# Inverse real DFT of the layer 1 attention: half-range cosine and sine products with mirroring on the Vector engine, and the Nyquist term added there per token

A Trainium2 kernel in raw Bass, reviewed for correctness before it was run.

## The reference

~~~python
import numpy as np
import jax
import jax.numpy as jnp
def _softmax(x, axis=-1):
    return jax.nn.softmax(x, axis=axis)
def _gelu(x):
    return jax.nn.gelu(x, approximate=True)
def _silu(x):
    return jax.nn.silu(x)
def _sigmoid(x):
    return jax.nn.sigmoid(x)
def _layernorm(x, axis=-1, eps=1e-05):
    m = jnp.mean(x, axis=axis, keepdims=True)
    v = jnp.var(x, axis=axis, keepdims=True)
    return (x - m) / jnp.sqrt(v + eps)
def _scatter_add(tgt, idx, src, axis=0):
    return tgt.at[idx].add(src)
def _segment_sum(src, seg, n):
    return jax.ops.segment_sum(src, seg, n)
kernel_name = 'mk_recurrent_d2_jaxref_r4_41cfc6'
def setup_inputs(seed: int=0):
    np.random.seed(seed)
    _w = jnp.asarray
    def _L0_attn_setup():
        import jax, jax.numpy as jnp
        import numpy as np
        NUM_HEADS = 16
        WINDOW = 64
        def _rel_pos_bias(rel_bias, window):
            coords = jnp.arange(window)
            rel = coords[:, None] - coords[None, :] + (window - 1)
            bias = rel_bias[rel]
            return jnp.transpose(bias, (2, 0, 1))
        key = jax.random.key(seed)
        ks = jax.random.split(key, 5)
        B, S, D = (8, 1024, 256)
        x = jax.random.normal(ks[0], (B, S, D), dtype=jnp.float32)
        qkv_w = jax.random.normal(ks[1], (D, 3 * D), dtype=jnp.float32) * (1.0 / np.sqrt(D))
        qkv_b = jnp.zeros((3 * D,), dtype=jnp.float32)
        proj_w = jax.random.normal(ks[2], (D, D), dtype=jnp.float32) * (1.0 / np.sqrt(D))
        proj_b = jnp.zeros((D,), dtype=jnp.float32)
        rel_bias = jax.random.normal(ks[3], (2 * WINDOW - 1, NUM_HEADS), dtype=jnp.float32) * 0.02
        return {'x': x, 'qkv_w': qkv_w, 'qkv_b': qkv_b, 'proj_w': proj_w, 'proj_b': proj_b, 'rel_bias': rel_bias}
    _L0_attn_in = _L0_attn_setup()
    def _L0_ffn_setup():
        import math
        import jax, jax.numpy as jnp
        import numpy as np
        CAPACITY_FACTOR = 1.25
        key = jax.random.key(seed)
        ks = jax.random.split(key, 5)
        B, S, H, F, E = (4, 1024, 256, 256, 32)
        scale_in = 1.0 / math.sqrt(H)
        scale_mid = 1.0 / math.sqrt(F)
        return {'x': jax.random.normal(ks[0], (B, S, H), dtype=jnp.float32), 'w_router': jax.random.normal(ks[1], (H, E), dtype=jnp.float32) * scale_in, 'w_gate': jax.random.normal(ks[2], (E, H, F), dtype=jnp.float32) * scale_in, 'w_up': jax.random.normal(ks[3], (E, H, F), dtype=jnp.float32) * scale_in, 'w_down': jax.random.normal(ks[4], (E, F, H), dtype=jnp.float32) * scale_mid}
    _L0_ffn_in = _L0_ffn_setup()
    def _L1_attn_setup():
        import jax, jax.numpy as jnp
        import numpy as np
        EPS = 1e-08
        def unit_projection(x):
            f = jnp.fft.fft(x)
            f = f / (jnp.abs(f) + EPS)
            return jnp.fft.ifft(f).real
        def bind(a, b):
            return jnp.fft.ifft(jnp.fft.fft(a) * jnp.fft.fft(b)).real
        def unbind(s, a):
            return jnp.fft.ifft(jnp.fft.fft(s) * jnp.conj(jnp.fft.fft(a))).real
        key = jax.random.key(seed)
        B, S, D = (4, 1024, 256)
        ks = jax.random.split(key, 7)
        scale = 1.0 / np.sqrt(D)
        x = jax.random.normal(ks[0], (B, S, D), dtype=jnp.float32)
        Wq = jax.random.uniform(ks[1], (D, D), jnp.float32, -scale, scale)
        bq = jax.random.uniform(ks[2], (D,), jnp.float32, -scale, scale)
        Wk = jax.random.uniform(ks[3], (D, D), jnp.float32, -scale, scale)
        bk = jax.random.uniform(ks[4], (D,), jnp.float32, -scale, scale)
        Wv = jax.random.uniform(ks[5], (D, D), jnp.float32, -scale, scale)
        bv = jax.random.uniform(ks[6], (D,), jnp.float32, -scale, scale)
        return {'x': x, 'Wq': Wq, 'bq': bq, 'Wk': Wk, 'bk': bk, 'Wv': Wv, 'bv': bv}
    _L1_attn_in = _L1_attn_setup()
    def _L1_ffn_setup():
        import jax, jax.numpy as jnp
        import numpy as np
        N_EMBED = 256
        FFN_HIDDEN = 1024
        NUM_EXPERTS = 8
        TOP_K = 2
        key = jax.random.key(seed)
        ks = jax.random.split(key, 8)
        d, f, E = (N_EMBED, FFN_HIDDEN, NUM_EXPERTS)
        s_d = 1.0 / np.sqrt(d)
        s_f = 1.0 / np.sqrt(f)
        return {'x': jax.random.normal(ks[0], (2, 512, d), dtype=jnp.float32), 'Wg': jax.random.uniform(ks[1], (d, E), jnp.float32, -s_d, s_d), 'bg': jax.random.uniform(ks[2], (E,), jnp.float32, -s_d, s_d), 'W1': jax.random.uniform(ks[3], (E, d, f), jnp.float32, -s_d, s_d), 'b1': jax.random.uniform(ks[4], (E, f), jnp.float32, -s_d, s_d), 'W2': jax.random.uniform(ks[5], (E, f, d), jnp.float32, -s_f, s_f), 'b2': jax.random.uniform(ks[6], (E, d), jnp.float32, -s_f, s_f)}
    _L1_ffn_in = _L1_ffn_setup()
    _d = {'L0_attn_x': _L0_attn_in['x'], 'L0_attn_qkv_w': _L0_attn_in['qkv_w'], 'L0_attn_qkv_b': _L0_attn_in['qkv_b'], 'L0_attn_proj_w': _L0_attn_in['proj_w'], 'L0_attn_proj_b': _L0_attn_in['proj_b'], 'L0_attn_rel_bias': _L0_attn_in['rel_bias'], 'L0_ffn_w_router': _L0_ffn_in['w_router'], 'L0_ffn_w_gate': _L0_ffn_in['w_gate'], 'L0_ffn_w_up': _L0_ffn_in['w_up'], 'L0_ffn_w_down': _L0_ffn_in['w_down'], 'L1_attn_Wq': _L1_attn_in['Wq'], 'L1_attn_bq': _L1_attn_in['bq'], 'L1_attn_Wk': _L1_attn_in['Wk'], 'L1_attn_bk': _L1_attn_in['bk'], 'L1_attn_Wv': _L1_attn_in['Wv'], 'L1_attn_bv': _L1_attn_in['bv'], 'L1_ffn_Wg': _L1_ffn_in['Wg'], 'L1_ffn_bg': _L1_ffn_in['bg'], 'L1_ffn_W1': _L1_ffn_in['W1'], 'L1_ffn_b1': _L1_ffn_in['b1'], 'L1_ffn_W2': _L1_ffn_in['W2'], 'L1_ffn_b2': _L1_ffn_in['b2']}
    _x0 = _d['L0_attn_x']
    _d['L0_attn_x'] = jax.random.normal(jax.random.fold_in(jax.random.key(seed), 1), (4, 1024, 256), dtype=_x0.dtype)
    del _x0
    return _d
def reference(L0_attn_x, L0_attn_qkv_w, L0_attn_qkv_b, L0_attn_proj_w, L0_attn_proj_b, L0_attn_rel_bias, L0_ffn_w_router, L0_ffn_w_gate, L0_ffn_w_up, L0_ffn_w_down, L1_attn_Wq, L1_attn_bq, L1_attn_Wk, L1_attn_bk, L1_attn_Wv, L1_attn_bv, L1_ffn_Wg, L1_ffn_bg, L1_ffn_W1, L1_ffn_b1, L1_ffn_W2, L1_ffn_b2):
    def _L0_attn_ref(x, qkv_w, qkv_b, proj_w, proj_b, rel_bias):
        import jax, jax.numpy as jnp
        import numpy as np
        NUM_HEADS = 16
        WINDOW = 64
        def _rel_pos_bias(rel_bias, window):
            coords = jnp.arange(window)
            rel = coords[:, None] - coords[None, :] + (window - 1)
            bias = rel_bias[rel]
            return jnp.transpose(bias, (2, 0, 1))
        B, S, D = x.shape
        H, W = (NUM_HEADS, WINDOW)
        hd = D // H
        nW = S // W
        scale = 1.0 / np.sqrt(hd)
        xw = x.reshape(B, nW, W, D)
        qkv = xw @ qkv_w + qkv_b
        qkv = qkv.reshape(B, nW, W, 3, H, hd)
        q, k, v = (qkv[..., 0, :, :], qkv[..., 1, :, :], qkv[..., 2, :, :])
        attn = jnp.einsum('bnqhd,bnkhd->bnhqk', q, k) * scale
        attn = attn + _rel_pos_bias(rel_bias, W)[None, None]
        attn = jax.nn.softmax(attn, axis=-1)
        out = jnp.einsum('bnhqk,bnkhd->bnqhd', attn, v)
        out = out.reshape(B, S, D)
        return out @ proj_w + proj_b
    def _L0_ffn_ref(x, w_router, w_gate, w_up, w_down):
        import math
        import jax, jax.numpy as jnp
        import numpy as np
        CAPACITY_FACTOR = 1.25
        B, S, H = x.shape
        E = w_gate.shape[0]
        T = B * S
        C = int(math.ceil(CAPACITY_FACTOR * T / E))
        xt = x.reshape(T, H)
        logits = xt @ w_router
        probs = jax.nn.softmax(logits, axis=-1)
        top1 = jnp.argmax(probs, axis=-1)
        gate = jnp.take_along_axis(probs, top1[:, None], axis=1)[:, 0]
        onehot = jax.nn.one_hot(top1, E, dtype=jnp.int32)
        pos = jnp.cumsum(onehot, axis=0)[jnp.arange(T), top1] - 1
        accepted = pos < C
        slot = jnp.where(accepted, top1 * C + pos, E * C)
        buf = jnp.zeros((E * C + 1, H), dtype=x.dtype).at[slot].set(xt)
        buf = buf[:E * C].reshape(E, C, H)
        g = jnp.einsum('ech,ehf->ecf', buf, w_gate)
        u = jnp.einsum('ech,ehf->ecf', buf, w_up)
        y = jnp.einsum('ecf,efh->ech', jax.nn.silu(g) * u, w_down)
        out_tok = y.reshape(E * C, H)[jnp.clip(slot, 0, E * C - 1)]
        out_tok = jnp.where(accepted[:, None], out_tok * gate[:, None], 0.0)
        return (xt + out_tok).reshape(B, S, H)
    def _L1_attn_ref(x, Wq, bq, Wk, bk, Wv, bv):
        import jax, jax.numpy as jnp
        import numpy as np
        EPS = 1e-08
        def unit_projection(x):
            f = jnp.fft.fft(x)
            f = f / (jnp.abs(f) + EPS)
            return jnp.fft.ifft(f).real
        def bind(a, b):
            return jnp.fft.ifft(jnp.fft.fft(a) * jnp.fft.fft(b)).real
        def unbind(s, a):
            return jnp.fft.ifft(jnp.fft.fft(s) * jnp.conj(jnp.fft.fft(a))).real
        query = unit_projection(jnp.einsum('bsd,ed->bse', x, Wq) + bq)
        keys = unit_projection(jnp.einsum('bsd,ed->bse', x, Wk) + bk)
        values = unit_projection(jnp.einsum('bsd,ed->bse', x, Wv) + bv)
        x_k = bind(keys, values)
        s = jnp.cumsum(x_k, axis=1)
        out = unbind(s, query)
        return out
    def _L1_ffn_ref(x, Wg, bg, W1, b1, W2, b2):
        import jax, jax.numpy as jnp
        import numpy as np
        N_EMBED = 256
        FFN_HIDDEN = 1024
        NUM_EXPERTS = 8
        TOP_K = 2
        gate_scores = jax.nn.softmax(x @ Wg + bg, axis=-1)
        topk_scores, topk_idx = jax.lax.top_k(gate_scores, TOP_K)
        topk_scores = topk_scores / (jnp.sum(topk_scores, axis=-1, keepdims=True) + 1e-08)
        onehot = jax.nn.one_hot(topk_idx, NUM_EXPERTS, dtype=x.dtype)
        combine_w = jnp.einsum('bsk,bske->bse', topk_scores, onehot)
        output = jnp.zeros_like(x)
        for e in range(NUM_EXPERTS):
            h = jax.nn.gelu(x @ W1[e] + b1[e])
            y = h @ W2[e] + b2[e]
            output = output + y * combine_w[..., e:e + 1]
        return output
    x = L0_attn_x
    xn = _layernorm(x, axis=-1)
    s = _L0_attn_ref(xn, L0_attn_qkv_w, L0_attn_qkv_b, L0_attn_proj_w, L0_attn_proj_b, L0_attn_rel_bias)
    g = _silu(_L0_ffn_ref(xn, L0_ffn_w_router, L0_ffn_w_gate, L0_ffn_w_up, L0_ffn_w_down))
    x = x + s * g
    xn = _layernorm(x, axis=-1)
    s = _L1_attn_ref(xn, L1_attn_Wq, L1_attn_bq, L1_attn_Wk, L1_attn_bk, L1_attn_Wv, L1_attn_bv)
    g = _silu(_L1_ffn_ref(xn, L1_ffn_Wg, L1_ffn_bg, L1_ffn_W1, L1_ffn_b1, L1_ffn_W2, L1_ffn_b2))
    x = x + s * g
    return x
_drawn_inputs = setup_inputs
def setup_inputs(seed=0):
    import zlib
    import numpy as np
    out = dict(_drawn_inputs(seed))
    spreads = {'L0_attn_qkv_b': (0.0, 0.1), 'L0_attn_proj_b': (0.0, 0.1)}
    factors = {'L0_attn_rel_bias': 8.0,
     'L1_attn_bq': 2.953,
     'L1_attn_bk': 4.019,
     'L1_attn_bv': 3.942,
     'L1_ffn_b1': 5.128,
     'L1_ffn_b2': 3.621}
    for name, (base, spread) in spreads.items():
        noise = np.random.default_rng([zlib.crc32(name.encode()), seed]).standard_normal(out[name].shape)
        drawn = base * np.exp(spread * noise) if base else spread * noise
        out[name] = jnp.asarray(drawn.astype(out[name].dtype))
    for name, factor in factors.items():
        out[name] = (out[name] * factor).astype(out[name].dtype)
    return out
~~~

## The kernel before

This version passed the check below.

Parts that the change does not touch are left out, as marked.

~~~python
import numpy as np
import concourse.bass as bass
from concourse import mybir
F32 = mybir.dt.float32
I32 = mybir.dt.int32
ALU = mybir.AluOpType
ACT = mybir.ActivationFunctionType
AX = mybir.AxisListType
P = 128
BATCH, SEQ, D = 4, 1024, 256
T = BATCH * SEQ
NT = T // P
KD = D // P
LN_EPS = 1e-5
HEADS, WIN = 16, 64
HD = D // HEADS
PAIRS = HEADS // 2
E0, F0 = 32, 256
CAP = -(-5 * T // (4 * E0))
SLOTS0 = E0 * CAP
E1, F1, TOPK = 8, 1024, 2
PAIR_SLOTS, SINGLE_SLOTS = T * TOPK // (2 * P), E1
SLOT_TILES = [2] * PAIR_SLOTS + [1] * SINGLE_SLOTS
SLOT_AT = [sum(SLOT_TILES[:n]) for n in range(len(SLOT_TILES))]
NSLOT = len(SLOT_TILES)
TILES1 = sum(SLOT_TILES)
SLOTS1 = TILES1 * P
assert (T * TOPK + E1 * (P - 1)) // P <= TILES1
KF1, WEXP = F1 // P, KD * F1 + F1 // P * D + F1 // P + D
UNIT_EPS, TOPK_EPS = 1e-8, 1e-8
CONST_COLS = {}
def constants():
    p = np.arange(P)
    parts = [
        ("ident", np.eye(P)),
        ("before", (p[:, None] < p[None, :])),
        ("upto", (p[:, None] <= p[None, :])),
        ("ones", np.ones((P, P))),
        ("head_scale", np.stack([(p // HD % 2 == e) * HD ** -0.5 for e in range(2)], 1)),
        ("iota0", np.tile(np.arange(E0), (P, 1))),
        ("iota0_low", np.tile(np.arange(E0) - E0, (P, 1))),
        ("iota1_low", np.tile(np.arange(E1) - E1, (P, 1))),
        ("result_row", (np.arange(TOPK * NT) * P)[None, :] + p[:, None] + 1),
        ("row_no", np.tile(np.arange(P), (P, 1))),
        ("slot_start", np.tile(np.array(SLOT_AT) * P, (P, 1))),
    ]
    at = 0
    for name, a in parts:
        CONST_COLS[name] = (at, at + a.shape[1])
        at += a.shape[1]
    const = np.concatenate([a for _, a in parts], 1).astype(np.float32)
    n, f = np.arange(D), np.arange(P)
    ang = 2 * np.pi * (np.outer(n, f) % D) / D
    alt = (-1.0) ** n
    dft = np.concatenate([np.cos(ang), -np.sin(ang), alt[:, None]], 1)
    dft[:, P] = 0.0
    w = np.where(f == 0, 1.0, 2.0)[:, None] / D
    inv_im = -w * np.sin(ang.T)
    inv_im[0] = alt / D
    inv = np.stack([w * np.cos(ang.T), inv_im], 1)
    return const, dft.astype(np.float32), inv.astype(np.float32)
CONSTS = constants()
class Waits:
    def __init__(self, engine):
        self.engine, self.seen = engine, {}
    def wait_ge(self, sem, value):
        if self.seen.get(sem, 0) < value:
            self.engine.wait_ge(sem, value)
            self.seen[sem] = value
class Count:
    def __init__(self):
        self.n = 0
# ... lines 73 to 78 left out
class Banks:
    def __init__(self):
        self.fills, self.frees, self.use = [0] * 8, [0] * 8, {}
    def take(self, item, bank, frees=1):
        before = self.frees[bank]
        self.fills[bank] += 1
        self.frees[bank] += frees
        self.use[item] = Use(bank, before, self.fills[bank], self.frees[bank])
GT = 4 * CAP // P
GROUP = 4
UNITS, UW, UT, SR, PR0, STEPS = NT // 2, 4, 2 * P, 2, 3, 2 * NT
FIRST_TILES = 8
FIRST_EXPERT_STEP = 7
DVE_BUSY_STEP = 50
QUARTERS = NT // 4
def schedule0(banks):
    plan, turns = [], {"misc": 0, "gu": 0}
    def bank_of(kind):
# ... lines 97 to 235 left out
CH = 2 * P
CHUNKS, PER_BATCH = T // CH, SEQ // CH
QQ, KK, VV = 0, 1, 2
HR, FIRST_H_BANK = 3, 2
WR = 3
XR = 3
YR = 6
ROWS_AT_ONCE = 8
ROW_GROUPS = [(k, t) for t in range(0, NT, ROWS_AT_ONCE) for k in range(TOPK)]
XS_AT = CHUNKS + 3
def schedule1(banks):
    plan, turns = [], {"spectra": 0}
    def add(what, *at):
        item = (what, *at)
        plan.append(item)
        if what == "spectra":
            for n in (KK, VV, QQ):
                turns["spectra"] += 1
                banks.take(("spectra", at[0], n), turns["spectra"] % 2)
        elif what == "nyq_count":
            banks.take(("nyq_upto",), 2)
            banks.take(("nyq_total",), 3)
        elif what == "route1_count":
            banks.take(("before1",), 4)
            banks.take(("total1",), 5)
        elif what == "nyq_turn":
            banks.take(item, 6)
        elif what in ("rows_of", "inverse"):
            banks.take(item, 7)
        elif what == "xg_turn":
            banks.take(item, 6)
        elif what == "w1":
            if at[0] == 0:
                for c in range(HR):
                    banks.take((*item, c), FIRST_H_BANK + c)
        elif what == "w2":
            banks.take(item, 5)
    add("layer1_first")
    add("spectra", 0)
    add("route1_scores")
    add("spectra", 1)
    add("nyq_count")
    add("route1_choose")
    add("magnitudes", 0)
    add("nyq_running")
    add("route1_count")
    add("route1_slots")
    for n in range(WR):
        add("load_weights", n)
    add("rows_of")
    for n in range(2):
        add("load_rows1", n)
    add("nyq_turn")
    add("spectra", 2)
    add("bind", 0)
    add("magnitudes", 1)
    add("route1_rest")
    add("xg_turn", 0)
    for n in range(NSLOT):
        ch = n + 1
        if n + 2 < NSLOT:
            add("load_rows1", n + 2)
        add("w1", n)
        if n + 1 < NSLOT:
            add("xg_turn", n + 1)
        if ch + 2 < CHUNKS:
            add("spectra", ch + 2)
        if ch < CHUNKS:
            add("bind", ch)
        add("w2", n)
        if ch + 1 < CHUNKS:
            add("magnitudes", ch + 1)
        if ch - 1 < CHUNKS:
            add("inverse", ch - 1)
        add("y1_out", n)
        if n + WR < NSLOT:
# ... lines 312 to 316 left out
def build(nc, a, out):
# ... lines 318 to 326 left out
    def dram(name, shape):
        return nc.dram_tensor(name, shape, F32, kind="Internal").ap()
    signal = nc.alloc_semaphore
    PS = nc.alloc_psum_tensor("PS", [P, 8, 512], F32)
# ... lines 331 to 347 left out
    C = {n: const[:, lo:hi] for n, (lo, hi) in CONST_COLS.items()}
# ... lines 349 to 360 left out
    NB = D + 1
    RN = E1 + 3
# ... lines 363 to 369 left out
    X = place("X", [P, NT, D])
    xn_base = top[0]
    XN = place("XN", [P, NT, D])
    after_xn = top[0]
    XT = place("XT", [P, NT // 2, KD, 2 * P])
    s_base = top[0]
    S = place("S", [P, NT, D])
# ... lines 377 to 404 left out
    KB = place("KB", [P, KD, UW, 4, WIN])
    VW = 2 * HD + 1
    VB = place("VB", [P, 2, 2, PAIRS, 2, VW])
# ... lines 408 to 411 left out
    PT = place("PT", [P, 2, KD, 4, P])
    after_pt = top[0]
    inv_sum = place("inv_sum", [P, KD, 4, 2])
    O = place("O", [P, 2, PAIRS, HD])
    OT = place("OT", [P, 2, P])
# ... lines 417 to 458 left out
    tile_f = place("tile_f", [P, TOPK, NT])
    in_tile = place("in_tile", [P, TOPK, NT])
    hot_tile = place("hot_tile", [P, 2, ROWS_AT_ONCE, TILES1])
    hot_row = place("hot_row", [P, 2, ROWS_AT_ONCE, P])
    row_v = place("row_v", [P, TILES1])
    row_empty = place("row_empty", [P, TILES1])
    row_token = place("row_token", [P, TILES1])
    assert top[0] <= work
    top[0] = work
    Wf = place("Wf", [P, 3, KD, NB])
    assert top[0] <= qkv_w_top
    top[0] = qkv_w_top
    inv = place("inv", [P, 2, D])
    nyq = place("nyq", [P, 3, NT])
    nyq_abs = place("nyq_abs", [P, 3, NT])
    nyq_sum = place("nyq_sum", [P, NT])
    nyq_scan = place("nyq_scan", [P, NT])
    nyq_reset = place("nyq_reset", [P, NT])
    nyq_T = place("nyq_T", [NT, P])
    Z = place("Z", [P, 3, 3, 2, CH])
    SQ = place("SQ", [P, 2, 3, 2, CH])
    MAG = place("MAG", [P, 3, 3, CH])
    PR = place("PR", [P, 2, 4, CH])
    RUN = place("RUN", [P, 2, 2, CH])
    U = place("U", [P, 2, 2, CH])
    s1 = place("s1", [P, 2, 2, D])
    KF = KF1
    top[0] = persistent_top
    WE = place("WE", [P, WR, WEXP])
    assert top[0] <= after_xn
    W1 = [WE[:, i, 0:KD * F1].rearrange("p (k n) -> p k n", k=KD) for i in range(WR)]
# ... lines 490 to 508 left out
    const_in = signal("const_in")
    x_in = [signal(f"x{q}_in") for q in range(QUARTERS)]
    table0_zeroed = signal("table0_zeroed")
    filled = signal("pool_filled")
    router0_in, qkv_w_in, attn_in = signal("router0_in"), signal("qkv_w_in"), signal("attn_in")
    router1_in, dft_in = signal("router1_in"), signal("dft_in")
    wn_in = [signal(f"wn{n}_in") for n in range(3)]
    ln_stat, ln_aggr, ln_var = signal("ln_stat"), signal("ln_aggr"), signal("ln_var")
    ln_root, ln_rstd, ln_xn = signal("ln_root"), signal("ln_rstd"), signal("ln_xn")
# ... lines 518 to 525 left out
    b_rep_done, bf_done, rn_done, wf_saved = signal("b_rep_done"), signal("bf_done"), signal("rn_done"), signal("wf_saved")
    rows_in = [signal(f"rows0_{i}_in") for i in range(2)]
    gu_in = [signal(f"gate_up{i}_in") for i in range(2)]
    dn_in = [signal(f"down{i}_in") for i in range(2)]
    tanh_done, silu0_done = signal("tanh_done"), signal("silu0_done")
    y0_copied = signal("y0_copied")
    y0_out = [signal(f"y0_{i}_out") for i in range(2)]
    got_in = [signal(f"got0_{i}_in") for i in range(2)]
    mixed0, gated0, scaled0, x1_ready = signal("mixed0"), signal("gated0"), signal("scaled0"), signal("x1_ready")
    x1_saved, xn_saved = signal("x1_saved"), signal("xn_saved")
    def wait_layer0_end(w):
        u = use["proj", NT - 1]
        w.wait_ge(free[u.bank], u.emptied)
        for i in range(2):
            w.wait_ge(y0_out[i], 16 * E0)
    wf_in, inv_in, s1_saved = signal("wf_in"), signal("inv_in"), [signal(f"s1_{i}_saved") for i in range(2)]
    nyq_row_in = [signal(f"nyq_row{i}_in") for i in range(2)]
    nyq_step, nyq_reset_ready, nyq_sum_ready = signal("nyq_step"), signal("nyq_reset_ready"), signal("nyq_sum_ready")
    nyq_scanned, nyq_T_ready = signal("nyq_scanned"), signal("nyq_T_ready")
    centered1, exp1_ready, hot1_ready, slot1_ready = signal("centered1"), signal("exp1_ready"), signal("hot1_ready"), signal("slot1_ready")
    weight1_ready, owner_ready = signal("weight1_ready"), signal("owner_ready")
    squared, mag_ready, rooted = signal("squared"), signal("mag_ready"), signal("rooted")
    inv_step, bound_step, ran, q_scaled = signal("inv_step"), signal("bound_step"), signal("ran"), signal("q_scaled")
    unbound, summed = signal("unbound"), signal("summed")
    h_full, gelu_done = signal("h_full"), signal("gelu_done")
    rows_cut, hot_tile_found, hot_tile_ready = signal("rows_cut"), signal("hot_tile_found"), signal("hot_tile_ready")
    hot_row_ready, hot_used = signal("hot_row_ready"), signal("hot_used")
    row_step, rows_ready = signal("row_step"), signal("rows_ready")
    we_in = [signal(f"weights{i}_in") for i in range(WR)]
    xg_in = [signal(f"xg{i}_in") for i in range(XR)]
    y1_out = [signal(f"y1_{i}_out") for i in range(YR)]
    both_in = [signal(f"both{q}_in") for q in range(QUARTERS)]
    weighed, mixed1, gated1, scaled1, out_ready = (signal("weighed"), signal("mixed1"), signal("gated1"),
                                                   signal("scaled1"), signal("out_ready"))
# ... lines 560 to 568 left out
    def wait_attn1_end(w):
        for i in range(2):
            w.wait_ge(s1_saved[i], 16 * (CHUNKS // 2))
        w.wait_ge(ran, 2 * CHUNKS)
        w.wait_ge(summed, 2 * CHUNKS)
    def wait_experts_read(w):
        for n in (NSLOT - 2, NSLOT - 1):
            u = use["w2", n]
            w.wait_ge(full[u.bank], u.filled)
    def tensor(e):
        w = Waits(e)
        def fill_from(u):
            w.wait_ge(free[u.bank], u.before)
        def emptied(item):
            w.wait_ge(free[use[item].bank], use[item].emptied)
        def turn(layer, g):
            w.wait_ge(const_in, 16)
# ... lines 586 to 615 left out
        for what, *at in plan0:
# ... lines 617 to 631 left out
            elif what == "route0_count":
                flat = hot0[:, :, :].rearrange("p t e -> p (t e)")
                w.wait_ge(hot0_ready, 1)
                for i in range(2):
                    for kind, of in (("before0", "before"), ("total0", "ones")):
                        u = use[kind, i]
                        fill_from(u)
                        e.matmul(PS[:, u.bank, :], C[of], flat[:, 512 * i:512 * (i + 1)], start=True,
                                 stop=True).then_inc(full[u.bank], 1)
            elif what in ("q", "k"):
                unit, = at
# ... lines 643 to 749 left out
            elif what == "route1":
# ... lines 751 to 753 left out
                w.wait_ge(rn_done, 1)
                fill_from(u)
                for t in range(g, g + 8):
                    emptied(("turn", 1, t // 2))
# ... lines 758 to 762 left out
        for what, *at in plan1:
            if what == "spectra":
# ... lines 765 to 768 left out
                for n in (KK, VV, QQ):
                    u = use["spectra", ch, n]
                    fill_from(u)
                    for part in range(2):
                        for k in range(KD):
                            m = e.matmul(PS[:, u.bank, part * CH:(part + 1) * CH], Wf[:, n, k, part * P:(part + 1) * P],
                                         XT[:, ch, k, :], start=k == 0, stop=k == KD - 1)
                    m.then_inc(full[u.bank], 1)
            elif what == "nyq_count":
                w.wait_ge(nyq_sum_ready, 1)
                for kind, of in (("nyq_upto", "upto"), ("nyq_total", "ones")):
                    u = use[kind,]
                    fill_from(u)
                    e.matmul(PS[:, u.bank, 0:NT], C[of], nyq_sum[:, :], start=True, stop=True).then_inc(full[u.bank], 1)
            elif what == "route1_count":
                w.wait_ge(hot1_ready, 1)
                for kind, of in (("before1", "before"), ("total1", "ones")):
                    u = use[kind,]
                    fill_from(u)
                    e.matmul(PS[:, u.bank, 0:NT * E1], C[of], both1[:, :, :].rearrange("p t e -> p (t e)"), start=True,
                             stop=True).then_inc(full[u.bank], 1)
            elif what == "nyq_turn":
                u = use["nyq_turn",]
                w.wait_ge(nyq_scanned, 1)
                fill_from(u)
                e.transpose(PS[0:NT, u.bank, 0:P], nyq_scan[:, :], ident).then_inc(full[u.bank], 1)
            elif what == "rows_of":
                u = use["rows_of",]
                fill_from(u)
                for i, (k, t) in enumerate(ROW_GROUPS):
                    w.wait_ge(hot_tile_ready, i + 1)
                    w.wait_ge(hot_row_ready, i + 1)
                    for j in range(ROWS_AT_ONCE):
                        m = e.matmul(PS[:, u.bank, 0:TILES1], hot_row[:, i % 2, j, :], hot_tile[:, i % 2, j, :],
                                     start=i + j == 0, stop=(i, j) == (len(ROW_GROUPS) - 1, ROWS_AT_ONCE - 1))
                    if i + 1 < len(ROW_GROUPS):
                        m.then_inc(hot_used, 1)
                m.then_inc(full[u.bank], 1)
            elif what == "inverse":
                ch, = at
                u = use["inverse", ch]
                w.wait_ge(summed, 2 * (ch + 1))
                w.wait_ge(nyq_row_in[ch % 2], 16 * (ch // 2 + 1))
                w.wait_ge(inv_in, 16)
                fill_from(u)
                for j in range(2):
                    for part in range(2):
                        m = e.matmul(PS[:, u.bank, j * D:(j + 1) * D], U[:, ch % 2, part, j * P:(j + 1) * P],
                                     inv[:, part, :], start=part == 0, stop=part == 1)
                m.then_inc(full[u.bank], 1)
            elif what == "xg_turn":
                n, = at
                u = use["xg_turn", n]
                w.wait_ge(xg_in[n % XR], 16 * sum(SLOT_TILES[n % XR:n + 1:XR]))
                fill_from(u)
                out_v = PS[:, u.bank, :].rearrange("p (k n) -> p k n", k=KD)
                for j in range(SLOT_TILES[n]):
                    for k in range(KD):
                        m = e.transpose(out_v[:, k, j * P:(j + 1) * P], xg[:, n % XR, j, k * P:(k + 1) * P], ident)
                m.then_inc(full[u.bank], 1)
            elif what == "w1":
# ... lines 830 to 833 left out
                for c in range(KF):
                    nth = KF * n + c
                    if nth < HR:
                        fill_from(use["w1", 0, c])
                    else:
                        w.wait_ge(gelu_done, nth - HR + 1)
# ... lines 840 to 843 left out
            elif what == "w2":
                n, = at
                u = use["w2", n]
                fill_from(u)
                for j in range(SLOT_TILES[n]):
                    for c in range(KF):
# ... lines 850 to 853 left out
    def vector(e):
        w = Waits(e)
        step, nyq_n, inv_n, bind_n = Count(), Count(), Count(), Count()
        def filled_by(u):
            w.wait_ge(full[u.bank], u.filled)
        def stats_of(layer, g):
# ... lines 860 to 901 left out
        def count_before(before, totals_use, n_e, reset, nth, totals, running, pos):
# ... lines 903 to 914 left out
            routed()
            e.tensor_tensor(flat[0], flat[0], flat[2], ALU.subtract).then_inc(route, step.step())
            routed()
            for i, u in enumerate(before):
# ... lines 919 to 924 left out
        for what, *at in plan0:
# ... lines 926 to 963 left out
            elif what == "route0_get":
# ... lines 965 to 969 left out
                e.tensor_tensor(logit0[:, :, :], logit0[:, :, :], over_experts(best0[:, :], E0),
                                ALU.subtract).then_inc(centered0, 1)
            elif what == "route0_gate":
                w.wait_ge(exp0_ready, 1)
# ... lines 974 to 1019 left out
            elif what == "score":
# ... lines 1021 to 1031 left out
                if s < DVE_BUSY_STEP:
                    w.wait_ge(sc_max_done, s + 1)
                    e.tensor_tensor(by_head, by_head, sc_max[:, r, :].unsqueeze(2).to_broadcast([P, KD * 4, WIN]),
                                    ALU.subtract).then_inc(sc_sub_dve, 1)
            elif what == "pv":
                t, = at
# ... lines 1038 to 1107 left out
        for what, *at in plan1:
# ... lines 1109 to 1122 left out
            elif what == "route1_scores":
# ... lines 1124 to 1126 left out
                e.tensor_tensor(sc1[:, :, :], sc1[:, :, :], over_experts(first1[:, :], E1),
                                ALU.subtract).then_inc(centered1, 1)
                nyq_done()
                e.scalar_tensor_tensor(out=nyq_abs[:, :, :], in0=nyq[:, :, :], scalar=-1.0, in1=nyq[:, :, :], op0=ALU.mult,
# ... lines 1131 to 1157 left out
            elif what == "nyq_running":
# ... lines 1159 to 1165 left out
                w.wait_ge(nyq_reset_ready, 1)
                e.tensor_tensor_scan(nyq_scan[:, :], nyq_reset[:, :], nyq_sum[:, :], 0.0, ALU.mult, ALU.add).then_inc(
                    nyq_step, nyq_n.step())
                nyq_done()
                e.tensor_tensor(nyq_scan[:, :], nyq_scan[:, :], nyq_sum[:, :], ALU.subtract).then_inc(nyq_step, nyq_n.step())
                nyq_done()
                e.tensor_tensor(nyq_scan[:, :], PS[:, upto.bank, 0:NT], nyq_scan[:, :], ALU.add).then_inc(free[upto.bank], 1)
                w.wait_ge(free[upto.bank], upto.emptied)
                e.tensor_tensor(nyq_scan[:, :], nyq_scan[:, :], nyq[:, QQ, :], ALU.mult).then_inc(nyq_scanned, 1)
            elif what == "route1_count":
                make_reset(reset1[:, :, :])
                count_before([use["before1",]], [use["total1",]], E1, reset1[:, :, :], 2, totals1[:, :, :],
                             running1[:, :, :], tmp1[:, :, :])
            elif what == "route1_slots":
# ... lines 1180 to 1192 left out
                routed()
                e.tensor_tensor(part, part, whole, ALU.subtract).then_inc(route, step.step())
                routed()
                for i in range(2):
# ... lines 1197 to 1204 left out
                routed()
                e.tensor_tensor(rows_base[:, :, :], rows_end[:, :, :], rows_f[:, :, :], ALU.subtract).then_inc(
                    route, step.step())
                routed()
                e.tensor_tensor(rows_base[:, 1, :], rows_base[:, 1, :], rows_end[:, 0, :], ALU.subtract).then_inc(
                    route, step.step())
                e.tensor_tensor(later1[:, :, :], tmp1[:, :, :], over_tiles(whole, E1), ALU.is_ge).then_inc(
# ... lines 1212 to 1242 left out
                routed()
                e.tensor_tensor(owner_f[:, 1, :], owner_f[:, 1, :], owner_f[:, 0, :], ALU.subtract).then_inc(
                    route, step.step())
                routed()
                e.tensor_tensor(owner_f[:, 1, :], owner_f[:, 1, :], in_singles[:, :], ALU.mult).then_inc(route, step.step())
                routed()
                e.tensor_tensor(owner_f[:, 0, :], owner_f[:, 0, :], owner_f[:, 1, :], ALU.add).then_inc(route, step.step())
                routed()
                e.tensor_scalar(owner_f[:, 0, :], owner_f[:, 0, :], float(E1 - 1), None, ALU.min).then_inc(
                    route, step.step())
                routed()
                e.tensor_copy(slot_expert[:, :], owner_f[0:1, 0, :]).then_inc(owner_ready, 1)
            elif what == "nyq_turn":
                u = use["nyq_turn",]
                filled_by(u)
                e.tensor_copy(nyq_T[:, :], PS[0:NT, u.bank, 0:P]).then_inc(free[u.bank], 1)
            elif what == "rows_of":
                w.wait_ge(rows_cut, 1)
                for i, (k, t) in enumerate(ROW_GROUPS):
                    some = slice(t, t + ROWS_AT_ONCE)
                    w.wait_ge(hot_used, i - 1)
                    e.tensor_tensor(hot_tile[:, i % 2, :, :],
                                    C["row_no"][:, 0:TILES1].unsqueeze(1).to_broadcast([P, ROWS_AT_ONCE, TILES1]),
                                    tile_f[:, k, some].unsqueeze(2).to_broadcast([P, ROWS_AT_ONCE, TILES1]),
                                    ALU.is_equal).then_inc(hot_tile_found, 1)
                    e.tensor_tensor(hot_row[:, i % 2, :, :],
                                    C["row_no"].unsqueeze(1).to_broadcast([P, ROWS_AT_ONCE, P]),
                                    in_tile[:, k, some].unsqueeze(2).to_broadcast([P, ROWS_AT_ONCE, P]),
                                    ALU.is_equal).then_inc(hot_row_ready, 1)
                u = use["rows_of",]
                filled_by(u)
                e.tensor_copy(row_v[:, :], PS[:, u.bank, 0:TILES1]).then_inc(free[u.bank], 1)
                w.wait_ge(free[u.bank], u.emptied)
                e.tensor_scalar(row_empty[:, :], row_v[:, :], 0.5, None, ALU.is_lt).then_inc(row_step, 1)
                e.tensor_scalar(row_v[:, :], row_v[:, :], 1.0, None, ALU.subtract).then_inc(row_step, 1)
                w.wait_ge(row_step, 2)
                e.tensor_scalar(row_token[:, :], row_v[:, :], float(T), -float(T), ALU.is_ge, ALU.mult).then_inc(row_step, 1)
# ... lines 1280 to 1297 left out
            elif what == "bind":
# ... lines 1299 to 1326 left out
                w.wait_ge(unbound, ch - 1)
                for part, (x0, x1, op) in enumerate(((0, 1, ALU.subtract), (2, 3, ALU.add))):
                    initial = 0.0 if ch % PER_BATCH == 0 else RUN[:, 1 - i, part, CH - 1:CH]
                    w.wait_ge(bound_step, bind_n.n - 1 + part)
                    e.tensor_tensor_scan(RUN[:, i, part, :], PR[:, 0, x0, :], PR[:, 0, x1, :], initial, ALU.add,
                                         op).then_inc(ran, 1)
                w.wait_ge(ran, 2 * ch + 2)
                w.wait_ge(q_scaled, ch + 1)
                w.wait_ge(summed, 2 * ch)
                e.tensor_tensor(PR[:, 1, 0:2, :], RUN[:, i, :, :], Z[:, i3, QQ, :, :], ALU.mult)
                e.tensor_tensor(PR[:, 1, 2, :], RUN[:, i, 1, :], Z[:, i3, QQ, 0, :], ALU.mult)
                e.tensor_tensor(PR[:, 1, 3, :], RUN[:, i, 0, :], Z[:, i3, QQ, 1, :], ALU.mult).then_inc(unbound, 1)
                w.wait_ge(unbound, ch + 1)
                if ch >= 2:
                    u = use["inverse", ch - 2]
                    w.wait_ge(full[u.bank], u.filled)
                e.tensor_tensor(U[:, i, 0, :], PR[:, 1, 0, :], PR[:, 1, 1, :], ALU.add).then_inc(summed, 1)
                e.tensor_tensor(U[:, i, 1, :], PR[:, 1, 2, :], PR[:, 1, 3, :], ALU.subtract).then_inc(summed, 1)
            elif what == "w2":
                n, = at
                u, tiles = use["w2", n], SLOT_TILES[n]
                filled_by(u)
                w.wait_ge(we_in[n % WR], 16 * (n // WR + 1))
                if n < YR:
                    wait_rows_known(w)
                else:
                    w.wait_ge(y1_out[n % YR], 16 * sum(SLOT_TILES[n % YR:n:YR]))
                e.tensor_tensor(y1[:, n % YR, 0:tiles, :], PS[:, u.bank, 0:tiles * D].rearrange("p (j d) -> p j d", d=D),
                                b2[n % WR].unsqueeze(1).to_broadcast([P, tiles, D]), ALU.add).then_inc(free[u.bank], 1)
            elif what == "last":
                for q in range(QUARTERS):
# ... lines 1358 to 1369 left out
    def scalar(e):
        w = Waits(e)
        def filled_by(u):
            w.wait_ge(full[u.bank], u.filled)
        for what, *at in plan0:
# ... lines 1375 to 1378 left out
            elif what == "turn":
                layer, g = at
                for pair in range(g // 2, g // 2 + 4):
                    u = use["turn", layer, pair]
                    filled_by(u)
                    e.activation(XT[:, pair, :, :], PS[:, u.bank, :].rearrange("p (k n) -> p k n", k=KD),
                                 ACT.Copy).then_inc(free[u.bank], 1)
            elif what == "route0_get":
                w.wait_ge(centered0, 1)
# ... lines 1388 to 1418 left out
            elif what == "fold":
                for n in range(3):
                    for c in range(KD):
                        filled_by(use["wf", n, c])
                        e.activation(WF0[:, n, c, :], PS[:, c, 0:NB], ACT.Copy).then_inc(free[c], 1)
                    w.wait_ge(dft_in, 48)
                    w.wait_ge(bf_part, n + 1)
                    e.activation(b_rep[:, :, :], bn[:, n, :].unsqueeze(2).to_broadcast([P, KD, P]), ACT.Copy).then_inc(
                        b_rep_done, 1)
                filled_by(use["bf",])
                e.activation(bf[:, :, :], PS[:, 2, 0:6].rearrange("p (n r) -> p n r", n=3), ACT.Copy).then_inc(bf_done, 1)
                e.activation(nyq_b[:, :], PS[:, 2, 8:11], ACT.Copy).then_inc(free[2], 1)
                for c in range(KD):
                    w.wait_ge(free[c], use["wf", 2, c].emptied)
                e.activation(router1[:, :, E1:RN].rearrange("p k n -> p n k"), WF0[:, :, :, D], ACT.Copy).then_inc(rn_done, 1)
            elif what == "score":
                s, = at
# ... lines 1436 to 1448 left out
            elif what == "pturn":
# ... lines 1450 to 1455 left out
                else:
                    last = use["pv", t - 2, 1]
                    w.wait_ge(full[last.bank], last.filled)
                e.activation(PT[:, t % 2, c, :, :].rearrange("p g n -> p (g n)"), PS[:, u.bank, :], ACT.Copy).then_inc(
                    free[u.bank], 1)
            elif what == "oturn":
# ... lines 1462 to 1467 left out
                e.activation(OT[:, :, :].rearrange("p e (w q) -> p w e q", w=2),
                             PS[:, u.bank, 0:2 * P].rearrange("p (w e q) -> p w e q", w=2, e=2), ACT.Copy).then_inc(
                    free[u.bank], 1)
            elif what == "rows":
# ... lines 1472 to 1480 left out
                e.activation(rowsT[:, grp % 2, :, t * P:(t + 1) * P],
                             PS[:, u.bank, 0:KD * P].rearrange("p (k n) -> p k n", k=KD), ACT.Copy).then_inc(
                    free[u.bank], 1)
            elif what == "gu":
# ... lines 1485 to 1498 left out
            elif what == "route1":
                g, = at
                u = use["route1", g]
                filled_by(u)
                e.activation(router1_out[:, g:g + 8, :], PS[:, 4, 0:8 * RN].rearrange("p (t n) -> p t n", n=RN),
                             ACT.Copy).then_inc(free[4], 1)
        for what, *at in plan1:
            if what == "spectra":
# ... lines 1507 to 1513 left out
                for n in (KK, VV, QQ):
                    u = use["spectra", ch, n]
                    filled_by(u)
                    for part in range(2):
                        m = e.activation(Z[:, i3, n, part, :], PS[:, u.bank, part * CH:(part + 1) * CH], ACT.Identity,
                                         bias=bf[:, n, part:part + 1], scale=1.0)
                    m.then_inc(free[u.bank], 1)
                    w.wait_ge(free[u.bank], u.emptied)
                    w.wait_ge(mag_ready, ch - 1)
                    m = e.activation(SQ[:, i, n, :, :], Z[:, i3, n, :, :], ACT.Square)
                m.then_inc(squared, 1)
            elif what == "magnitudes":
                ch, = at
                w.wait_ge(mag_ready, ch + 1)
                e.activation(MAG[:, ch % 3, :, :], MAG[:, ch % 3, :, :], ACT.Sqrt).then_inc(rooted, 1)
            elif what == "route1_scores":
                w.wait_ge(centered1, 1)
                w.wait_ge(x1_ready, QUARTERS)
                e.activation(prob1[:, :, :], sc1[:, :, :], ACT.Exp).then_inc(exp1_ready, 1)
            elif what == "inverse":
                ch, = at
                i, u = ch % 2, use["inverse", ch]
                filled_by(u)
                w.wait_ge(s1_saved[i], 16 * (ch // 2))
                e.activation(s1[:, i, :, :].rearrange("p j d -> p (j d)"), PS[:, u.bank, :], ACT.Copy).then_inc(
                    free[u.bank], 1)
            elif what == "xg_turn":
                n, = at
                u, rows = use["xg_turn", n], SLOT_TILES[n] * P
                filled_by(u)
                if n < 2:
                    wait_x_free(w)
                else:
                    w.wait_ge(h_full, KF * (n - 1))
                e.activation(xgT[:, n % 2, :, 0:rows], PS[:, u.bank, :].rearrange("p (k n) -> p k n", k=KD)[:, :, 0:rows],
                             ACT.Copy).then_inc(free[u.bank], 1)
            elif what == "w1":
                n, = at
# ... lines 1552 to 1573 left out
    def gpsimd(e):
# ... lines 1575 to 1585 left out
        for what, *at in plan0:
# ... lines 1587 to 1594 left out
            elif what == "score":
                s, = at
                if s >= DVE_BUSY_STEP:
# ... lines 1598 to 1600 left out
                    e.tensor_tensor(by_head, by_head, sc_max[:, r, :].unsqueeze(2).to_broadcast([P, KD * 4, WIN]),
                                    ALU.subtract).then_inc(sc_sub_pool, 1)
            elif what == "down":
                ex, = at
# ... lines 1605 to 1667 left out
    def sync(e):
# ... lines 1669 to 1735 left out
                e.dma_start(x1_view[:, 4 * q:4 * q + 4, :], X[:, 4 * q:4 * q + 4, :]).then_inc(x1_saved, 16)
        def load_xs(q):
            four = slice(4 * q, 4 * q + 4)
            e.dma_start(xs[q][:, 0, :, :], x1_view[:, four, :]).then_inc(x_in[q], 16)
            e.dma_start(xs[q][:, 1, :, :], s1_view[:, four, :]).then_inc(x_in[q], 16)
        for what, *at in plan1:
            if what == "layer1_first":
                u = use["v", UNITS - 1]
                w.wait_ge(full[u.bank], u.filled)
                w.wait_ge(wf_saved, 16)
                e.dma_start(Wf[:, :, :, :].rearrange("p n k f -> p (n k f)"), wf_dram).then_inc(wf_in, 16)
                wait_layer0_end(w)
                e.dma_start(inv[:, :, :], a["inv"]).then_inc(inv_in, 16)
            elif what == "bind":
                ch, = at
                i, known = ch % 2, use["nyq_turn",]
                w.wait_ge(free[known.bank], known.emptied)
                w.wait_ge(summed, 2 * (ch + 1))
                e.dma_start(U[0:1, i, 1, :].rearrange("o (t n) -> o t n", n=P), nyq_T[2 * ch:2 * ch + 2, :]).then_inc(
                    nyq_row_in[i], 16)
            elif what == "inverse":
                ch, = at
                u = use["inverse", ch]
                w.wait_ge(free[u.bank], u.emptied)
                e.dma_start(s1_dram[ch * CH:(ch + 1) * CH, :].rearrange("(t p) d -> p t d", p=P),
                            s1[:, ch % 2, :, :]).then_inc(s1_saved[ch % 2], 16)
            elif what == "load_weights":
                n, = at
                w.wait_ge(owner_ready, 1)
                if n < WR:
                    wait_x_free(w)
                else:
# ... lines 1768 to 1793 left out
def kernel(**inputs):
# ... lines 1795 to 1820 left out
    for name, v in data.items():
        arrays[f"in_{name}"] = np.ascontiguousarray(v)
        a[name] = nc.dram_tensor(f"in_{name}", v.shape, mybir.dt.from_np(v.dtype), kind="ExternalInput").ap()
    out = nc.dram_tensor("out", (T, D), F32, kind="ExternalOutput").ap()
# ... lines 1825 to 1828 left out
~~~

## The change

The inverse transform uses the symmetry of a real DFT: one matmul gives the cosine part for samples 0 to 128, and a second gives the sine part for samples 1 to 127. This halves the moving columns and removes accumulation. The Vector engine adds the Nyquist coefficient, which already lies per token in `nyq_scan`, to the cosine part. It then writes the difference, reversed, into samples 255 to 129 and the sum into samples 1 to 127. The transpose of the Nyquist values, their DMA into row 0 of `U` and the ScalarE evacuation are removed.

~~~diff
--- before.py
+++ after.py
@@ -27,8 +27,9 @@
 SLOTS1 = TILES1 * P
 assert (T * TOPK + E1 * (P - 1)) // P <= TILES1
 KF1, WEXP = F1 // P, KD * F1 + F1 // P * D + F1 // P + D
 UNIT_EPS, TOPK_EPS = 1e-8, 1e-8
+HALF = D // 2 + 1
 CONST_COLS = {}
 def constants():
     p = np.arange(P)
     parts = [
@@ -54,11 +55,10 @@
     alt = (-1.0) ** n
     dft = np.concatenate([np.cos(ang), -np.sin(ang), alt[:, None]], 1)
     dft[:, P] = 0.0
     w = np.where(f == 0, 1.0, 2.0)[:, None] / D
-    inv_im = -w * np.sin(ang.T)
-    inv_im[0] = alt / D
-    inv = np.stack([w * np.cos(ang.T), inv_im], 1)
+    inv = np.concatenate([(w * np.cos(ang.T))[:, 0:HALF], (-w * np.sin(ang.T))[:, 1:HALF - 1],
+                          np.tile(alt[0:HALF] / D, (P, 1))], 1)
     return const, dft.astype(np.float32), inv.astype(np.float32)
 CONSTS = constants()
 class Waits:
     def __init__(self, engine):
@@ -257,10 +257,8 @@
             banks.take(("nyq_total",), 3)
         elif what == "route1_count":
             banks.take(("before1",), 4)
             banks.take(("total1",), 5)
-        elif what == "nyq_turn":
-            banks.take(item, 6)
         elif what in ("rows_of", "inverse"):
             banks.take(item, 7)
         elif what == "xg_turn":
             banks.take(item, 6)
@@ -284,9 +282,8 @@
         add("load_weights", n)
     add("rows_of")
     for n in range(2):
         add("load_rows1", n)
-    add("nyq_turn")
     add("spectra", 2)
     add("bind", 0)
     add("magnitudes", 1)
     add("route1_rest")
@@ -467,15 +464,14 @@
     top[0] = work
     Wf = place("Wf", [P, 3, KD, NB])
     assert top[0] <= qkv_w_top
     top[0] = qkv_w_top
-    inv = place("inv", [P, 2, D])
+    inv = place("inv", [P, D + HALF])
     nyq = place("nyq", [P, 3, NT])
     nyq_abs = place("nyq_abs", [P, 3, NT])
     nyq_sum = place("nyq_sum", [P, NT])
     nyq_scan = place("nyq_scan", [P, NT])
     nyq_reset = place("nyq_reset", [P, NT])
-    nyq_T = place("nyq_T", [NT, P])
     Z = place("Z", [P, 3, 3, 2, CH])
     SQ = place("SQ", [P, 2, 3, 2, CH])
     MAG = place("MAG", [P, 3, 3, CH])
     PR = place("PR", [P, 2, 4, CH])
@@ -538,11 +534,10 @@
         w.wait_ge(free[u.bank], u.emptied)
         for i in range(2):
             w.wait_ge(y0_out[i], 16 * E0)
     wf_in, inv_in, s1_saved = signal("wf_in"), signal("inv_in"), [signal(f"s1_{i}_saved") for i in range(2)]
-    nyq_row_in = [signal(f"nyq_row{i}_in") for i in range(2)]
     nyq_step, nyq_reset_ready, nyq_sum_ready = signal("nyq_step"), signal("nyq_reset_ready"), signal("nyq_sum_ready")
-    nyq_scanned, nyq_T_ready = signal("nyq_scanned"), signal("nyq_T_ready")
+    nyq_scanned, even_part, mirrored = signal("nyq_scanned"), signal("even_part"), signal("mirrored")
     centered1, exp1_ready, hot1_ready, slot1_ready = signal("centered1"), signal("exp1_ready"), signal("hot1_ready"), signal("slot1_ready")
     weight1_ready, owner_ready = signal("weight1_ready"), signal("owner_ready")
     squared, mag_ready, rooted = signal("squared"), signal("mag_ready"), signal("rooted")
     inv_step, bound_step, ran, q_scaled = signal("inv_step"), signal("bound_step"), signal("ran"), signal("q_scaled")
@@ -786,13 +781,8 @@
                     u = use[kind,]
                     fill_from(u)
                     e.matmul(PS[:, u.bank, 0:NT * E1], C[of], both1[:, :, :].rearrange("p t e -> p (t e)"), start=True,
                              stop=True).then_inc(full[u.bank], 1)
-            elif what == "nyq_turn":
-                u = use["nyq_turn",]
-                w.wait_ge(nyq_scanned, 1)
-                fill_from(u)
-                e.transpose(PS[0:NT, u.bank, 0:P], nyq_scan[:, :], ident).then_inc(full[u.bank], 1)
             elif what == "rows_of":
                 u = use["rows_of",]
                 fill_from(u)
                 for i, (k, t) in enumerate(ROW_GROUPS):
@@ -807,15 +797,14 @@
             elif what == "inverse":
                 ch, = at
                 u = use["inverse", ch]
                 w.wait_ge(summed, 2 * (ch + 1))
-                w.wait_ge(nyq_row_in[ch % 2], 16 * (ch // 2 + 1))
                 w.wait_ge(inv_in, 16)
                 fill_from(u)
                 for j in range(2):
-                    for part in range(2):
-                        m = e.matmul(PS[:, u.bank, j * D:(j + 1) * D], U[:, ch % 2, part, j * P:(j + 1) * P],
-                                     inv[:, part, :], start=part == 0, stop=part == 1)
+                    for part, cols in enumerate((slice(0, HALF), slice(HALF, D))):
+                        m = e.matmul(PS[:, u.bank, j * D + cols.start:j * D + cols.stop],
+                                     U[:, ch % 2, part, j * P:(j + 1) * P], inv[:, cols], start=True, stop=True)
                 m.then_inc(full[u.bank], 1)
             elif what == "xg_turn":
                 n, = at
                 u = use["xg_turn", n]
@@ -1251,12 +1240,8 @@
                 e.tensor_scalar(owner_f[:, 0, :], owner_f[:, 0, :], float(E1 - 1), None, ALU.min).then_inc(
                     route, step.step())
                 routed()
                 e.tensor_copy(slot_expert[:, :], owner_f[0:1, 0, :]).then_inc(owner_ready, 1)
-            elif what == "nyq_turn":
-                u = use["nyq_turn",]
-                filled_by(u)
-                e.tensor_copy(nyq_T[:, :], PS[0:NT, u.bank, 0:P]).then_inc(free[u.bank], 1)
             elif what == "rows_of":
                 w.wait_ge(rows_cut, 1)
                 for i, (k, t) in enumerate(ROW_GROUPS):
                     some = slice(t, t + ROWS_AT_ONCE)
@@ -1341,8 +1326,25 @@
                     u = use["inverse", ch - 2]
                     w.wait_ge(full[u.bank], u.filled)
                 e.tensor_tensor(U[:, i, 0, :], PR[:, 1, 0, :], PR[:, 1, 1, :], ALU.add).then_inc(summed, 1)
                 e.tensor_tensor(U[:, i, 1, :], PR[:, 1, 2, :], PR[:, 1, 3, :], ALU.subtract).then_inc(summed, 1)
+            elif what == "inverse":
+                ch, = at
+                i, u = ch % 2, use["inverse", ch]
+                filled_by(u)
+                w.wait_ge(nyq_scanned, 1)
+                w.wait_ge(inv_in, 16)
+                w.wait_ge(s1_saved[i], 16 * (ch // 2))
+                products = PS[:, u.bank, :].rearrange("p (j n) -> p j n", n=D)
+                for j in range(2):
+                    e.scalar_tensor_tensor(out=s1[:, i, j, 0:HALF], in0=inv[:, D:D + HALF], scalar=nyq_scan[:, 2 * ch + j:2 * ch + j + 1],
+                                           in1=products[:, j, 0:HALF], op0=ALU.mult, op1=ALU.add).then_inc(even_part, 1)
+                w.wait_ge(even_part, 2 * ch + 2)
+                e.tensor_tensor(s1[:, i, :, D - 1:HALF - 1:-1], s1[:, i, :, 1:HALF - 1], products[:, :, HALF:D],
+                                ALU.subtract).then_inc(mirrored, 1)
+                w.wait_ge(mirrored, ch + 1)
+                e.tensor_tensor(s1[:, i, :, 1:HALF - 1], s1[:, i, :, 1:HALF - 1], products[:, :, HALF:D],
+                                ALU.add).then_inc(free[u.bank], 1)
             elif what == "w2":
                 n, = at
                 u, tiles = use["w2", n], SLOT_TILES[n]
                 filled_by(u)
@@ -1529,15 +1531,8 @@
             elif what == "route1_scores":
                 w.wait_ge(centered1, 1)
                 w.wait_ge(x1_ready, QUARTERS)
                 e.activation(prob1[:, :, :], sc1[:, :, :], ACT.Exp).then_inc(exp1_ready, 1)
-            elif what == "inverse":
-                ch, = at
-                i, u = ch % 2, use["inverse", ch]
-                filled_by(u)
-                w.wait_ge(s1_saved[i], 16 * (ch // 2))
-                e.activation(s1[:, i, :, :].rearrange("p j d -> p (j d)"), PS[:, u.bank, :], ACT.Copy).then_inc(
-                    free[u.bank], 1)
             elif what == "xg_turn":
                 n, = at
                 u, rows = use["xg_turn", n], SLOT_TILES[n] * P
                 filled_by(u)
@@ -1744,16 +1739,9 @@
                 w.wait_ge(full[u.bank], u.filled)
                 w.wait_ge(wf_saved, 16)
                 e.dma_start(Wf[:, :, :, :].rearrange("p n k f -> p (n k f)"), wf_dram).then_inc(wf_in, 16)
                 wait_layer0_end(w)
-                e.dma_start(inv[:, :, :], a["inv"]).then_inc(inv_in, 16)
-            elif what == "bind":
-                ch, = at
-                i, known = ch % 2, use["nyq_turn",]
-                w.wait_ge(free[known.bank], known.emptied)
-                w.wait_ge(summed, 2 * (ch + 1))
-                e.dma_start(U[0:1, i, 1, :].rearrange("o (t n) -> o t n", n=P), nyq_T[2 * ch:2 * ch + 2, :]).then_inc(
-                    nyq_row_in[i], 16)
+                e.dma_start(inv[:, :], a["inv"]).then_inc(inv_in, 16)
             elif what == "inverse":
                 ch, = at
                 u = use["inverse", ch]
                 w.wait_ge(free[u.bank], u.emptied)
~~~

## The check

The check is the build for the chip, then a run in the instruction-level simulator with its race detector on. The run must end, and the outputs must be finite and agree with the reference within bounds. The ways it can end:

A. it passes
B. a data race: two accesses to the same memory (SBUF, PSUM or DRAM) that nothing orders, a PSUM bank conflict among them
C. a semaphore race: a wait that different increments can meet, or an increment or clear that is not ordered with a wait and can change what the wait sees
D. deadlock or hang: instructions wait on each other for ever, whether the build finds the cycle, the simulator stops, or the run times out
E. NaN or inf turns up in an output or on the way
F. wrong values: finite, but they differ from the reference by more than the check allows
G. a read of memory that was never written or still holds another tile's data, or an access out of bounds
H. the build refuses the kernel: no space, an operand or instruction that the hardware rules do not allow, or a check of the builder such as low-precision accumulation
I. the chip stops the program with an error

## The review, before the run

**Algebra and layout.** `inv` has 129 + 127 + 129 = 385 columns, which matches `place("inv", [P, D + HALF])`. With E the cosine part and O the sine part, s[n] = E[n] + O[n] and s[256-n] = E[n] - O[n]. The Nyquist sign is even about 128, so it belongs in E.

Samples 0 and 128 come only from E, where the sine is zero. The slice `D - 1:HALF - 1:-1` runs 255..129, 127 elements. It pairs with 1..127 and with product columns 129..255, so sample 1 lands in 255 and sample 127 in 129.

Row 0 of `U[.., 1, :]` is no longer overwritten, but row 0 of the sine table is zero and the value there is finite. `nyq_scan[:, 2 * ch + j]` is the same (token, tile) value that the transposed copy delivered.

**PSUM bank 7.** The four matmuls cover columns 0–128, 129–255, 256–384 and 385–511, so every column read is written. Each has `start=True, stop=True`. The Trainium skill's PSUM page says such a start clears written-bits over the bank but leaves data, and no group accumulates later.

PE refills after `fill_from(u)`. The single `free` increment per chunk sits on the last `tensor_tensor`. The earlier readers of the bank are closed by `wait_ge(even_part, 2 * ch + 2)` and `wait_ge(mirrored, ch + 1)`. `take` still counts one free per fill.

**s1.** Vector writes `s1[i]` after `wait_ge(s1_saved[i], 16 * (ch // 2))`: 0 for chunks 0 and 1, 16 for 2 and 3, 112 for 14 and 15. Sync stores after `free[u.bank]` reaches `u.emptied`, which follows all four Vector writes. The in-place final add follows the mirrored read through `mirrored`. The skill's VectorE page requires a semaphore for same-engine read-after-write, and each dependent step has one.

**Counts.** `even_part` gains 2 per chunk, ending at 32. `mirrored` gains 1, ending at 16. Only Vector increments and waits on them.

**U.** PE reads after `summed >= 2 * (ch + 1)`. Vector rewrites `U[i]` only after `full` of inverse `ch - 2`. The DMA writer is gone, so dropping `nyq_row_in` is sound.

**Deadlock.** In trip n Vector now blocks in inverse(n), after bind(n+1), w2(n) and magnitudes(n+2). PE needs bind(n), the bank freed by inverse(n-1), and w2(n). ACT's spectra(n+3) needs `mag_ready >= n + 2`, supplied by GpSimd in spectra(n+1). The store that frees `s1` is inverse(n-2). All are earlier in the common plan, so no cycle forms.

**Lifetimes.** `nyq_scan` must now live to chunk 15. It lies between `inv` and `Z`, and its reads precede the stores that `wait_attn1_end` waits for. `inv` is read by Vector after `inv_in`.

Removing `nyq_T` and shrinking `inv` moves later buffers down about 1 KB over layer 0 memory. The first-writer waits on ACT and Vector are not all shown. Plan0's final route1 work and `wait_layer0_end` should order this region as a whole.

**Operand rules.** Every Vector instruction has one PSUM input, all start at partition 0, and offsets are fp32-aligned. An odd column count already occurs with `NB` = 257. Removing bank 6's `nyq_turn` leaves `xg_turn` with recomputed counts. Semaphores fall by one overall.

**Least trusted place.** `s1[:, i, :, D - 1:HALF - 1:-1]` is the only reversed slice in sight, and it is an output. The skill's VectorE page lists step -1 as valid for its packed mode, so the engine walks backwards. What remains open is whether the builder's slicing and footprint code accept it. A stale `nyq_turn` reference in unseen lines would also stop the build, though every visible one is gone.

Chances: A 0.74, B 0.06, C 0.01, D 0.03, E 0.01, F 0.04, G 0.02, H 0.08, I 0.01.

Forecast: A

## The result

The version passed the check. It also gave the right result on a Trainium2 chip.

## Why

The version holds because each thing the old code got from accumulation, the transpose, the DMA or ScalarE has a visible replacement.

**Algebra.** `HALF` is 129. The first matmul gives the even part E for samples 0..128 and the second gives the odd part O for samples 1..127. The Vector engine forms E - O into 255..129 and E + O into 1..127. Samples 0 and 128 keep E alone, because the sine is zero there.

The reversed slice `D - 1:HALF - 1:-1` has 127 elements, as do `1:HALF - 1` and `HALF:D`. A stop one lower would have made it 128 long, against 127. Adding before subtracting would have put E, not E - O, in the mirrored half. Neither slip was run.

**Nyquist term.** The old path transposed `nyq_scan` so that a row could be placed in partition 0 of `U`. The new output already has tokens on partitions, so `nyq_scan[:, 2 * ch + j:2 * ch + j + 1]` is the right per-partition scalar. The last column is 2 * 15 + 1 = 31, inside `NT` = 32.

`w.wait_ge(nyq_scanned, 1)` orders it after its last write. Row 0 of `U[:, i, 1, :]` is still written by the final subtract in `bind`, so it is finite, and its sine weight is zero.

**Bank 7.** The four matmuls write 0–128, 129–255, 256–384 and 385–511, each with `start=True, stop=True`. Nothing accumulates afterwards, so a start that clears written-bits takes nothing from its neighbours.

There is one `free[u.bank]` increment per chunk, on the last Vector instruction. `w.wait_ge(even_part, 2 * ch + 2)` and `w.wait_ge(mirrored, ch + 1)` put the earlier readers before it. An increment on the subtract instead would have let PE refill the bank, and the store begin, before the final add had ended. That was not run.

**s1.** The final add overwrites 1..127 in place, and the subtract reads those same elements. `mirrored` separates the two. `even_part` separates both from the `scalar_tensor_tensor` that produced E. The buffer's reuse wait, `w.wait_ge(s1_saved[i], 16 * (ch // 2))`, moved from ScalarE to Vector with the writes. The store still waits for `u.emptied`, which now follows all four writes.

**Progress.** In the common plan Vector reaches inverse(n) after bind(n+1), w2(n) and magnitudes(n+2). PE reaches inverse(n) after w2(n). PE's needs from Vector there are `summed` from bind(n) and bank 7 freed by inverse(n-1), or by rows_of for chunk 0, and both stand earlier in Vector's order. Had Vector's inverse(n) depended on PE's inverse(n+1), the two would have blocked each other, since that fill waits for the bank that Vector's inverse(n) frees. No such wait is printed.

**Lifetime.** `nyq_scan` is now read up to chunk 15. That read precedes `mirrored`, the last `free` increment and the last `s1` store, and `wait_attn1_end` waits for both `s1_saved` counts.

**Not settled by the printed code.** Removing `nyq_T` and narrowing `inv` moves the later buffers of that region. Some of their first-write waits lie in omitted lines. The clean race detector shows that this run ordered them, but not which line did it.

## On a chip

A simulator pass leaves open whether the silicon writes a step -1 fp32 output in the same order and keeps neighbouring PSUM data when a later start clears only the bits. The second rests on the PSUM rule that the review cites; for the first nothing shown covers this fp32 form directly. The right result reported from a Trainium2 chip answers both for this kernel.

## The review in hindsight

The forecast was right. The deciding step was closing bank 7 and `s1` together: "The single `free` increment per chunk sits on the last `tensor_tensor`", with the two waits that place the earlier readers before it. The deadlock trace, with every need placed earlier in the common plan, removed the other main danger of moving work from ScalarE to Vector.

Two points were weaker than they read. "Plan0's final route1 work and `wait_layer0_end` should order this region as a whole" was an expectation, since the first-writer waits are partly omitted; only the run confirms it. The support offered for the reversed output came from the conditions of a packed mode for 16-bit data, while `s1` is fp32, so it was an analogy. The review did keep that slice as its least trusted place and gave the build's refusal 0.08, which matches how little the code alone could show.

## What to carry to other kernels

When an evacuation moves to another engine and becomes several instructions, check that the buffer-free increment sits on the last one. Move the reuse wait for the destination to the new writer, and trace its place in each engine's order for a cycle. When a transform is split by symmetry, count both ends of each slice and work out which samples belong to one part alone. Do the subtraction that reads a value before the in-place addition that overwrites it, with a wait between them.
